# A change to a kernel

A Trainium2 kernel in raw Bass. Each change is traced through the code before it is run; then its result is given, and at the end why.

## The inputs

From the reference program:

~~~python
kernel_name = 'mk_adj_resnorm_d1_adj_r2_3b1262'
_drawn_inputs = setup_inputs
def setup_inputs(seed: int=0):
    np.random.seed(seed)
    _w = jnp.asarray
    def _rec_inputs():
        import jax
        import jax.numpy as jnp
        _gk = jax.random.key(seed)
        x = -0.0002928 + 1 * jax.random.normal(jax.random.fold_in(_gk, 1), (16, 512, 256), jnp.float32)
        _w = (1.0 + jnp.arange(512, dtype=jnp.float32)) ** (-0.5)
        _w = _w / _w.mean()
        _pij = jnp.clip(0.015625 * _w[:, None] * _w[None, :], 0.0, 1.0)
        _a = jax.random.uniform(jax.random.fold_in(_gk, 2), (16, 512, 512)) < _pij
        _a = jnp.logical_or(_a, jnp.swapaxes(_a, -1, -2))
        _a = jnp.logical_or(_a, jnp.eye(512, dtype=bool))
        _af = _a.astype(jnp.float32)
        _af = _af * jax.random.uniform(jax.random.fold_in(_gk, 3), (16, 512, 512), jnp.float32, 0.05, 1)
        adj = _af
        return (x, adj)
    x, adj = _rec_inputs()
    def _L0_gnn_setup():
        import jax, jax.numpy as jnp
        import numpy as np
        B, N, DIN, DOUT, K = (4, 1024, 256, 256, 3)
        key = jax.random.key(seed)
        ks = jax.random.split(key, 8)
        X = jax.random.normal(ks[0], (B, N, DIN), dtype=jnp.float32)
        A = jax.random.uniform(ks[1], (B, N, N), dtype=jnp.float32)
        Wv = jax.random.normal(ks[2], (DIN, DOUT), dtype=jnp.float32) * 0.02
        bv = jax.random.normal(ks[3], (DOUT,), dtype=jnp.float32) * 0.02
        aw = jax.random.normal(ks[4], (2 * DOUT, 1), dtype=jnp.float32) * 0.05
        ab = jax.random.normal(ks[5], (1,), dtype=jnp.float32) * 0.05
        Wk = jax.random.normal(ks[6], (K, DIN, DOUT), dtype=jnp.float32) * 0.02
        bk = jax.random.normal(ks[7], (K, DOUT), dtype=jnp.float32) * 0.02
        return {'X': X, 'A': A, 'Wv': Wv, 'bv': bv, 'aw': aw, 'ab': ab, 'Wk': Wk, 'bk': bk}
    _L0_gnn_all = _L0_gnn_setup()
    _L0_gnn_in = {k: v for k, v in _L0_gnn_all.items() if k in ('Wv', 'bv', 'aw', 'ab', 'Wk', 'bk')}
    del _L0_gnn_all
    return {'x': x, 'adj': adj, 'L0_gnn_Wv': _L0_gnn_in['Wv'], 'L0_gnn_bv': _L0_gnn_in['bv'], 'L0_gnn_aw': _L0_gnn_in['aw'], 'L0_gnn_ab': _L0_gnn_in['ab'], 'L0_gnn_Wk': _L0_gnn_in['Wk'], 'L0_gnn_bk': _L0_gnn_in['bk']}
def setup_inputs(seed=0):
    import zlib
    import numpy as np
    out = dict(_drawn_inputs(seed))
    spreads = {}
    factors = {'L0_gnn_Wv': 4.355, 'L0_gnn_bv': 23.591, 'L0_gnn_aw': 4.428}
    for name, (base, spread) in spreads.items():
        noise = np.random.default_rng([zlib.crc32(name.encode()), seed]).standard_normal(out[name].shape)
        drawn = base * np.exp(spread * noise) if base else spread * noise
        out[name] = jnp.asarray(drawn.astype(out[name].dtype))
    for name, factor in factors.items():
        out[name] = (out[name] * factor).astype(out[name].dtype)
    return out
~~~

## The kernel

This version passes the check below. Parts that the changes do not touch are left out, as marked.

~~~python
from contextlib import ExitStack
import concourse.bass as bass
from concourse import mybir
ALU = mybir.AluOpType
ACT = mybir.ActivationFunctionType
F32 = mybir.dt.float32
F32R = mybir.dt.float32r
P = 128
ROWSUM_EPS = 1e-12
LN_EPS = 1e-5
PAR = 2
WARM_UP = 22
SQUARE = 32
def build(nc, xT, adjT, x, WvT, a_bv, Wk, bk, si_row, out):
    G, N, D = x.shape
    NB = N // P
    KB = D // P
    STEPS = Wk.shape[0]
    assert NB == 4 and KB == 2 and STEPS == 3 and G % 2 == 0 and G >= 8
    HD = D // 2
    PW = HD + 2
    CW = D + PW
    SC = D + HD
    WA = 2 * D
    U1 = D + 2
    PAIR = NB // 2
    HALF = N // 2
# ... lines 28 to 36 stand in the diff
        return g4 - 4 * PAR + n
    with ExitStack() as ctx:
        def sb(name, shape, dt=F32):
# ... lines 40 to 55 left out
        bias_row = sb("bias_row", [P, 2, PW])
        ident = sb("ident", [P, P])
        xT_raw = sb("xT_raw", [P, KB, N])
# ... lines 59 to 64 left out
        x_in = sb("x_in", [P, NB, D])
        c_one = [sb(f"c_one{u}", [P, NB, CW]) for u in range(PAR)]
        c_two = sb("c_two", [P, NB, CW])
        snap = [sb(f"snap{r}", [P, CW]) for r in range(2)]
        u_two = [sb(f"u_two{r}", [P, CW]) for r in range(2)]
        g0s = [sb(f"g0s{u}", [P, NB, 2, PW]) for u in range(PAR)]
        factors = [sb(f"factors{u}", [P, NB, 2]) for u in range(PAR)]
# ... lines 72 to 98 left out
        res_t = sb("res", [P, NB, D])
        t_raw = c_two
        x1_raw = s_raw[:, :, :].rearrange("p (k q) n -> p k (q n)", k=KB)
        h = w_raw[:, :, :, :].rearrange("p k h c -> p (k h c)")[:, 0:NB * D].rearrange("p (b d) -> p b d", b=NB)
        y_last = s_raw
        x_last = xT_raw[:, :, :].rearrange("p k (b d) -> p (k b) d", d=D)
        res_last = adj_in[0][:, 0:2, :].rearrange("p k (b d) -> p (k b) d", d=D)
# ... lines 106 to 111 stand in the diff
            return s_lo[0] if is_last(g4) else v_lo_t
        def y_of(g4):
            return y_last if is_last(g4) else y_t
        def x_in_of(g4):
            return x_last if is_last(g4) else x_in
# ... lines 117 to 130 left out
        xT_loaded = [sem(f"xT_loaded{u}") for u in range(PAR)]
        adj_loaded = [sem(f"adj_loaded{u}") for u in range(PAR)]
        x_loaded = sem("x_loaded")
        stored = sem("stored")
# ... lines 135 to 150 left out
        x_split = sem("x_split")
        s_summed = sem("s_summed")
# ... lines 153 to 172 left out
        g2_ready = sem("g2_ready")
        g0s_ready = sem("g0s_ready")
        z_done = sem("z_done")
        si_turned = sem("si_turned")
        si_row_stored = sem("si_row_stored")
        si_spread = sem("si_spread")
        factors_done = sem("factors_done")
        ones_ready = sem("ones_ready")
        exp_done = sem("exp_done")
# ... lines 182 to 191 left out
        h_done = sem("h_done")
# ... lines 193 to 198 left out
        res_ready = sem("res_ready")
# ... lines 200 to 205 left out
        last_stored = sem("last_stored")
        last_x_loaded = sem("last_x_loaded")
        block = ctx.enter_context(nc.Block())
        LAST = G - 1
        LOOP_FROM, LOOP_TO = 3, G - 5
        PAIR4 = 4 * PAR
        def loads(g4, u):
            return 2 * g4 + 16 - 8 * u
        @block.sync
        def _(sp):
# ... lines 216 to 232 stand in the diff
                sp.wait_ge(si_turned, g4)
                sp.dma_start(row_of, si_turn[0:P:SQUARE // NB, :]).then_inc(si_row_stored, 16)
                sp.wait_ge(si_row_stored, 4 * g4)
                if not isinstance(g4, int) or g4 > 4:
                    sp.wait_ge(exp_done, g4)
                sp.dma_start(si_wide[:, :], si_row.to_broadcast([P, N])).then_inc(si_spread, 16)
# ... lines 239 to 243 left out
            sp.dma_start(xT_raw[:, :, HALF:N], xT_of[0, 0][:, :, HALF:N]).then_inc(xT_loaded[0], 16)
            sp.wait_ge(zeroed, 1)
            sp.dma_start(bias_parts[0:STEPS, :, 0:HD], bk.rearrange("s (h n) -> s h n", h=2)).then_inc(rows_loaded, 16)
            load_xT(0, 4, 1, first=True)
            load_adj(0, 0, 0)
            load_adj(0, 4, 1)
# ... lines 250 to 279 stand in the diff
        def _(pool):
            nc.gpsimd.memset(bias_parts[:, :, :], 0.0).then_inc(zeroed, 1)
# ... lines 282 to 315 left out
            def sum_x(g4, u):
# ... lines 317 to 354 left out
            def low_g2(g4, u, half):
                rows = slice(2 * half, 2 * half + 2)
                pool.wait_ge(g2h_ready, fast(g4, 4 - 2 * half))
                nc.gpsimd.tensor_tensor(g2_lo[u][:, rows, :], c_two[:, rows, 0:D], g2_hi[u][:, rows, 0:D].bitcast(F32),
                                        ALU.subtract).then_inc(g2_ready, 2)
# ... lines 360 to 366 left out
            def norm(g4, half):
                rows = slice(2 * half, 2 * half + 2)
                n = done(g4, 2 * half + 2)
                pool.wait_ge(dev_done, n)
                nc.gpsimd.tensor_scalar(var_eps[:, rows], dev_sum[:, rows], 1.0 / D, LN_EPS, ALU.mult, ALU.add)\
                    .then_inc(eps_done, 2)
                if half == 0 and (not isinstance(g4, int) or g4 > 0):
                    pool.wait_ge(res_ready, g4)
                pool.wait_ge(eps_done, n)
                nc.gpsimd.tensor_tensor(rstd[:, rows], var_eps[:, rows], minus_half[:, :], ALU.pow)\
                    .then_inc(rstd_done, 2)
                pool.wait_ge(mean_done, n)
                pool.wait_ge(rstd_done, n)
                nc.gpsimd.tensor_tensor(shift[:, rows], minus_mean[:, rows], rstd[:, rows], ALU.mult)\
                    .then_inc(norm_ready, 2)
            sum_weights()
            low_x(4, 1)
            sum_x(8, 0)
# ... lines 385 to 400 stand in the diff
                low_g2(g4 + 8, u, 1)
# ... lines 402 to 410 stand in the diff
            with pool.Fori(4 * LOOP_FROM, 4 * LOOP_TO, PAIR4) as pair4:
# ... lines 412 to 418 stand in the diff
            mean(LAST4 - 8, 1)
            norm(LAST4 - 8, 0)
            norm(LAST4 - 8, 1)
            for half in range(2):
                mean(LAST4 - 4, half)
                norm(LAST4 - 4, half)
# ... lines 425 to 441 left out
        def _(pe):
            def products_a(g4, u, blocks, k_tiles=range(KB)):
                for b in blocks:
                    if isinstance(g4, int) and g4 == LAST4 and b < 2:
                        pe.wait_ge(c21_done, fast(LAST4, 2 * b - 2))
                        pe.wait_ge(x_split, done(LAST4, 4))
                    elif b >= 2 or g4 >= 4:
                        pe.wait_ge(g2_ready, done(g4, b - 1))
                    rows = slice(b * P, (b + 1) * P)
                    for k in k_tiles:
                        bank = ps_a[:, b % 2, :].rearrange("p (h d) -> p h d", h=2)
                        nc.tensor.matmul(bank, xT_hi[u][:, k, rows], w_hi[:, k, :, 0:D], start=k == 0, stop=False)
                        nc.tensor.matmul(bank, xT_hi[u][:, k, rows], w_lo[:, k, :, 0:D], start=False, stop=False)
                        end = nc.tensor.matmul(bank, xT_lo[u][:, k, rows], w_hi[:, k, :, 0:D], start=False,
                                               stop=k == KB - 1)
                    if KB - 1 in k_tiles:
                        end.then_inc(wa_done, 1)
            def products_b(g4, u, b, start=False):
                if g4 == 0 and b % 2 == 0:
                    pe.wait_ge(x_split, done(g4, b + 2))
                elif b == 0:
                    pe.wait_ge(x_split, done(g4, 4))
                if g4 == LAST4 and b < 2:
                    pe.wait_ge(c12_done, fast(LAST4, 2 * b - 2))
                elif g4 == LAST4:
                    pe.wait_ge(g0s_ready, done(g4, b - 1))
                elif g4 > 0:
                    pe.wait_ge(g0s_ready, done(g4, b - 3))
                rows = slice(b * P, (b + 1) * P)
                bank = (ps_u[:, b, 0:2 * PW] if start else ps_b[:, b % 2, 0:2 * PW]).rearrange("p (h c) -> p h c", h=2)
# ... lines 472 to 481 left out
            def m1(g4, u, r):
                if r == 0:
                    pe.wait_ge(x_split, done(g4, 4))
                if isinstance(g4, int) and g4 == 8:
                    pe.wait_ge(g2_ready, done(4, 3 + r))
                else:
                    pe.wait_ge(c21_done, fast(g4, 2 * r - 2))
                three(ps_a[:, r, 0:CW], quarter(xT_hi[u], 0, 0, r), quarter(xT_lo[u], 0, 0, r), w_hi[:, 0, 0, :],
# ... lines 490 to 495 stand in the diff
                three(ps_b[:, r, 0:CW], quarter(xT_hi[u], 0, 1, r), quarter(xT_lo[u], 0, 1, r), w_hi[:, 1, 0, :],
                      w_lo[:, 1, 0, :], start=True).then_inc(m2_done, 2)
            def m6(g4, u, r):
                if r == 0:
                    pe.wait_ge(s_ready, fast(g4, 4))
                    if isinstance(g4, int) and g4 == 8:
                        pe.wait_ge(t_ready, 4)
                pe.wait_ge(snap1_ready, fast(g4, 2 * r + 2))
                three(ps_a[:, r, 0:CW], combo(s_hi[u], 1, r), combo(s_lo[u], 1, r), t_hi[:, 1, :], t_lo[:, 1, :])\
                    .then_inc(m6_done, 2)
            def m5(g4, u, r):
                pe.wait_ge(c11_done, fast(g4, 2 * r + 2))
                three(ps_b[:, r, 0:CW], combo(s_hi[u], 0, r), combo(s_lo[u], 0, r), t_hi[:, 0, :], t_lo[:, 0, :],
                      start=True).then_inc(m5_done, 2)
            def m7(g4, u, r):
                pe.wait_ge(snap2_ready, fast(g4, 2 * r + 2))
                three(ps_a[:, r, 0:CW], combo(s_hi[u], 2, r), combo(s_lo[u], 2, r), t_hi[:, 2, :], t_lo[:, 2, :])\
                    .then_inc(m7_done, 2)
            def m4(g4, u, r):
                pe.wait_ge(snap3_ready, fast(g4, 2 * r + 2))
                three(ps_a[:, r, 0:CW], quarter(xT_hi[u], 1, 1, r), quarter(xT_lo[u], 1, 1, r), t_hi[:, 3, :],
                      t_lo[:, 3, :]).then_inc(m4_done, 2)
            def m3(g4, u, r):
                pe.wait_ge(c22_done, fast(g4, 2 * r + 2))
                three(ps_b[:, r, 0:CW], combo(s_hi[u], 3, r), combo(s_lo[u], 3, r), w_hi[:, 1, 1, :], w_lo[:, 1, 1, :])\
                    .then_inc(m3_done, 2)
            def spread_first_si():
                pe.wait_ge(g0s_ready, 4)
# ... lines 524 to 527 left out
            def apply_1(g4, u, b, sources=range(NB), bank=None):
# ... lines 529 to 534 left out
                bank = ps_u[:, b, :] if bank is None else bank
                blockwise = isinstance(g4, int) and g4 in (0, 4, LAST4)
# ... lines 537 to 551 left out
            def apply_2(g4, u, b, sources=range(NB)):
                pe.wait_ge(v_ready, done(g4, max(sources) + 1))
                bank = ps_u[:, b, 0:D]
                cols = slice(b * P, (b + 1) * P)
                v_hi, v_lo = v_hi_of(g4), v_lo_of(g4)
                for j in sources:
                    nc.tensor.matmul(bank, al_hi[u][:, j, cols], v_hi[:, j, :], start=j == 0, stop=False)
                    nc.tensor.matmul(bank, al_hi[u][:, j, cols], v_lo[:, j, :], start=False, stop=False)
                    end = nc.tensor.matmul(bank, al_lo[u][:, j, cols], v_hi[:, j, :], start=False,
                                           stop=j == NB - 1)
                if NB - 1 in sources:
                    end.then_inc(t2_done, 1)
            ALL = range(NB)
# ... lines 565 to 612 left out
            for b in ALL:
                apply_1(0, 0, b, sources=ALL[:2])
            for b in ALL:
                apply_1(0, 0, b, sources=ALL[2:])
            def both(m, g4, u):
                m(g4, u, 0)
# ... lines 619 to 630 stand in the diff
            apply_1(4, 1, 0)
            both(m3, 8, 0)
            apply_1(4, 1, 1)
            apply_1(4, 1, 2)
            both(m1, 12, 1)
            apply_1(4, 1, 3)
            def step(g4, u, fast_next=True):
# ... lines 638 to 653 left out
            for g in range(1, LOOP_FROM):
                step(4 * g, g % 2)
            with pe.Fori(4 * LOOP_FROM, 4 * LOOP_TO, PAIR4) as pair4:
                step(pair4, 1)
                step(pair4 + 4, 0)
# ... lines 659 to 675 stand in the diff
                    apply_2(ONE, 0, b, sources)
            free_banks = [ps_b[:, 0, :], ps_b[:, 1, :], ps_a[:, 0, :], ps_a[:, 1, :]]
            pe.wait_ge(g0s_ready, 4 * G)
            for sources in (ALL[:2], ALL[2:]):
                for b in ALL[:2]:
# ... lines 681 to 684 left out
            for b in ALL[:3]:
                pe.wait_ge(h_done, done(ONE, b + 1))
# ... lines 687 to 689 left out
            pe.wait_ge(h_done, done(ONE, 4))
            apply_2(LAST4, 1, 3)
        @block.scalar
        def _(act):
            def split_x(g4, u):
                act.wait_ge(xT_loaded[u], loads(g4, u))
                if g4 > 4:
                    act.wait_ge(m4_done, fast(g4, -4))
                nc.scalar.activation(xT_hi[u][:, :, :], x1_raw if g4 == 4 else xT_raw[:, :, :], ACT.Copy)\
                    .then_inc(xh_ready, 4)
            def split_quarters(g4, u):
                act.wait_ge(xT_loaded[u], loads(g4, u))
                if isinstance(g4, int) and g4 < 16:
                    act.wait_ge(wa_done, g4 - 4)
                else:
                    act.wait_ge(m4_done, fast(g4, -4))
                nc.scalar.activation(xT_hi[u][:, :, 0:HALF], xT_raw[:, :, 0:HALF], ACT.Copy).then_inc(xh_ready, 2)
                nc.scalar.activation(xT_hi[u][:, 1, HALF:N], xT_raw[:, 1, HALF:N], ACT.Copy).then_inc(xh_ready, 2)
            def split_sums(g4, u):
                act.wait_ge(s_summed, fast(g4, 4))
                if not isinstance(g4, int) or g4 >= 16:
                    act.wait_ge(m3_done, fast(g4, -4))
                nc.scalar.activation(s_hi[u][:, :, :], s_raw[:, :, :], ACT.Copy).then_inc(sh_ready, 4)
            def snap_1(g4, r):
                act.wait_ge(m1_done, fast(g4, 2 * r + 2))
                if not isinstance(g4, int) or g4 > 8:
                    act.wait_ge(c22_done, fast(g4, 2 * r - 2))
                nc.scalar.activation(snap[r][:, :], ps_a[:, r, 0:CW], ACT.Copy).then_inc(snap1_ready, 2)
            def snap_2(g4, r):
                act.wait_ge(m6_done, fast(g4, 2 * r + 2))
                if not isinstance(g4, int) or g4 > 8:
                    act.wait_ge(c12_done, fast(g4, 2 * r - 2))
                nc.scalar.activation(u_two[r][:, :], ps_a[:, r, 0:CW], ACT.Copy).then_inc(snap2_ready, 2)
            def snap_3(g4, r):
                act.wait_ge(m7_done, fast(g4, 2 * r + 2))
                act.wait_ge(c11_done, fast(g4, 2 * r + 2))
                nc.scalar.activation(snap[r][:, :], ps_a[:, r, 0:CW], ACT.Copy).then_inc(snap3_ready, 2)
            def leave_c21(g4, u, r):
                act.wait_ge(m4_done, fast(g4, 2 * r + 2))
                nc.scalar.activation(c_one[u][:, 2 + r, :], ps_a[:, r, 0:CW], ACT.Copy).then_inc(c21_done, 2)
            def g2_high(g4, u, half):
                act.wait_ge(c22_done if half else c12_done, fast(g4, 4))
                if half:
                    act.wait_ge(t1_done, done(g4, -4))
                rows = slice(2 * half, 2 * half + 2)
                nc.scalar.activation(g2_hi[u][:, rows, 0:D], c_two[:, rows, 0:D], ACT.Copy).then_inc(g2h_ready, 2)
            def leave_a(g4, u, b):
                act.wait_ge(wa_done, done(wa_base(g4), b + 1))
                if b == 0 and g4 >= 8:
                    act.wait_ge(t1_done, done(g4, -4))
                if b in (0, 2) and g4 >= 8:
                    act.wait_ge(v_done, done(g4, b - 6))
                nc.scalar.activation(g2_hi[u][:, b, 0:D], ps_a[:, b % 2, D:WA], ACT.Copy)
                nc.scalar.activation(c_one[u][:, b, 0:D], ps_a[:, b % 2, 0:D], ACT.Copy).then_inc(g1_ready, 1)
            def factor(g4, u):
# ... lines 745 to 751 stand in the diff
                if b == 0 and first:
                    act.wait_ge(z_done, 1)
                elif b == 0:
# ... lines 755 to 761 stand in the diff
                    act.wait_ge(t2_done, done(g4, -4))
                rows = slice(2 * half, 2 * half + 2)
                nc.scalar.activation(al_hi[u][:, rows, :], alpha[:, rows, :], ACT.Copy).then_inc(alh_ready, 2)
            def v_high(g4, u, half):
                act.wait_ge(v_done, done(g4, 2 * half + 2))
                if half == 0 and (not isinstance(g4, int) or LAST4 > g4 >= 4):
                    act.wait_ge(t2_done, done(g4, 0))
                rows = slice(2 * half, 2 * half + 2)
                nc.scalar.activation(v_hi_of(g4)[:, rows, :], v[:, rows, :], ACT.Copy).then_inc(vh_ready, 2)
            def deviation(g4, b):
                act.wait_ge(mean_done, done(g4, b + 1))
                if b == 0 and (not isinstance(g4, int) or g4 > 0):
                    act.wait_ge(stored, 4 * g4)
# ... lines 775 to 779 left out
            def normalise(g4, half):
                act.wait_ge(norm_ready, done(g4, 2 * half + 2))
# ... lines 782 to 794 stand in the diff
            act.dma_start(a_bv_sb[:, :, :], a_bv).then_inc(a_loaded, 16)
            act.dma_start(wvT[:, :, :], WvT).then_inc(v_loaded, 16)
            act.wait_ge(ident_ready, 1)
            nc.scalar.activation(warm[:, :], ident[:, 0:1], ACT.Exp)
            act.wait_ge(x0_loaded, 16)
            nc.scalar.activation(xT_hi[0][:, :, 0:HALF], xT_raw[:, :, 0:HALF], ACT.Copy).then_inc(xh_ready, 2)
# ... lines 801 to 806 left out
            nc.scalar.activation(xT_hi[0][:, :, HALF:N], xT_raw[:, :, HALF:N], ACT.Copy).then_inc(xh_ready, 2)
# ... lines 808 to 820 left out
            factor(4, 1)
            split_quarters(8, 0)
            split_sums(8, 0)
            act.wait_ge(t_summed, 4)
            nc.scalar.activation(t_hi[:, :, :], t_raw[:, :, :], ACT.Copy).then_inc(th_ready, 4)
# ... lines 826 to 836 stand in the diff
            alpha_high(4, 1, 0)
            alpha_high(4, 1, 1)
# ... lines 839 to 857 stand in the diff
                exponential(g4 + 4, 1 - u, 0)
                exponential(g4 + 4, 1 - u, 1)
                snap_3(g4 + 8, 0)
# ... lines 861 to 913 stand in the diff
            normalise(ONE, 0)
            deviations(ONE, 1)
            act.wait_ge(mean_done, LAST4 + 2)
            for b in range(2):
                nc.scalar.activation(res_last[:, b, :], y_last[:, b, :], ACT.Square, bias=last_minus_mean[:, b:b + 1],
                                     accum_out=dev_sum[:, b:b + 1]).then_inc(dev_done, 1)
            normalise(ONE, 1)
            act.wait_ge(norm_ready, LAST4 + 2)
            for b in range(2):
# ... lines 923 to 947 stand in the diff
                    scores = c_two[:, :, SC:SC + 1]
                nc.vector.transpose(si_turn[:, :].rearrange("p (b r) -> p b r", b=NB),
                                    scores.to_broadcast([P, NB, SQUARE // NB])).then_inc(si_turned, 4)
            def g2_low(g4, u, b):
                dve.wait_ge(g1_ready, done(g4 if g4 < 8 else 8, b + 1))
                if b == 0 and g4 >= 8:
                    dve.wait_ge(g2_ready, g4)
                nc.vector.tensor_tensor(g2_lo[u][:, b, :], ps_a[:, b % 2, D:WA], g2_hi[u][:, b, 0:D].bitcast(F32),
                                        ALU.subtract).then_inc(g2_ready, 1)
            def c11(g4, u, r):
                dve.wait_ge(m2_done, fast(g4, 2 * r + 2))
                dve.wait_ge(snap1_ready, fast(g4, 2 * r + 2))
                nc.vector.tensor_tensor(c_one[u][:, r, :], ps_b[:, r, 0:CW], snap[r][:, :], ALU.add).then_inc(c11_done, 2)
            def c22(g4, u, r):
                dve.wait_ge(m5_done, fast(g4, 2 * r + 2))
                dve.wait_ge(snap3_ready, fast(g4, 2 * r + 2))
                if r == 0 and (not isinstance(g4, int) or g4 > 8):
                    dve.wait_ge(g2_ready, g4)
                    dve.wait_ge(g0s_ready, g4)
                nc.vector.tensor_tensor(c_two[:, 2 + r, :], ps_b[:, r, 0:CW], snap[r][:, :], ALU.add)\
                    .then_inc(c22_done, 2)
            def c12(g4, u, r):
                dve.wait_ge(m3_done, fast(g4, 2 * r + 2))
                dve.wait_ge(snap2_ready, fast(g4, 2 * r + 2))
                nc.vector.tensor_tensor(c_two[:, r, :], ps_b[:, r, 0:CW], u_two[r][:, :], ALU.add).then_inc(c12_done, 2)
            def times_adj(g4, u, half):
                dve.wait_ge(exp_done, done(g4, 2 * half + 2))
                if half == 0:
                    dve.wait_ge(factors_done, done(g4, 4))
                    dve.wait_ge(adj_loaded[u], loads(g4, u))
                for b in (2 * half, 2 * half + 1):
                    nc.vector.scalar_tensor_tensor(alpha[:, b, :], alpha[:, b, :], factors[u][:, b, 0:1],
                                                   adj_in[u][:, b, :], ALU.max, ALU.mult).then_inc(alpha_done, 1)
            def alpha_low(g4, u, half):
                dve.wait_ge(alh_ready, done(g4, 2 * half + 2))
                rows = slice(2 * half, 2 * half + 2)
                nc.vector.tensor_tensor(al_lo[u][:, rows, :], alpha[:, rows, :], al_hi[u][:, rows, :].bitcast(F32),
                                        ALU.subtract).then_inc(al_ready, 2)
            def row_sums(g4, u, half, banks=None):
# ... lines 987 to 989 left out
                nc.vector.scalar_tensor_tensor(denom[:, rows], factors[u][:, rows, 1], ROWSUM_EPS, banks[:, :, D],
                                               ALU.mult, ALU.add).then_inc(denom_done, 2)
# ... lines 992 to 995 left out
            def combine(g4, u, half, banks=None):
                dve.wait_ge(rcp_done, done(g4, 2 * half + 2))
                banks = ps_u[:, 2 * half:2 * half + 2, :] if banks is None else banks
                for b in range(2 * half, 2 * half + 2):
                    nc.vector.scalar_tensor_tensor(v[:, b, :], banks[:, b % 2, 0:D], rcp[u][:, b:b + 1],
                                                   c_one[u][:, b, 0:D], ALU.mult, ALU.add).then_inc(v_done, 1)
# ... lines 1002 to 1005 left out
                                        v_hi_of(g4)[:, rows, :].bitcast(F32), ALU.subtract).then_inc(v_ready, 2)
            def hidden(g4, u, b):
# ... lines 1008 to 1014 stand in the diff
                    if is_last(g4):
                        dve.wait_ge(last_x_loaded, 16)
                    else:
# ... lines 1018 to 1025 stand in the diff
                nodes = slice(half * HALF, (half + 1) * HALF)
                dve.wait_ge(xh_ready, 2 * half + 2)
                nc.vector.tensor_tensor(xT_lo[0][:, :, nodes], xT_raw[:, :, nodes],
                                        xT_hi[0][:, :, nodes].bitcast(F32), ALU.subtract).then_inc(x_split, 2)
# ... lines 1030 to 1041 left out
            for a, scale in enumerate((1.0, -1.0)):
                nc.vector.tensor_scalar(w_raw[:, :, a, SC],
                                        ps_b[:, 1, 0:2 * KB].rearrange("p (k a) -> p k a", a=2)[:, :, a], scale, None,
                                        ALU.mult).then_inc(setup, 1)
            dve.wait_ge(a_loaded, 16)
            dve.wait_ge(zeroed, 1)
            nc.vector.tensor_tensor(a_sum[:, :], a_bv_sb[:, :, 0], a_bv_sb[:, :, 1], ALU.add).then_inc(parts_ready, 1)
            dve.wait_ge(parts_ready, 1)
            nc.vector.tensor_tensor(a_sum[:, :], a_sum[:, :], a_bv_sb[:, :, 2], ALU.mult).then_inc(parts_ready, 1)
            dve.wait_ge(parts_ready, 2)
            nc.vector.scalar_tensor_tensor(bias_parts[:, 0, HD:HD + 1], a_sum[:, 0:1], a_sum[:, 1:2],
                                           a_bv_sb[:, 0, 3:4], ALU.add, ALU.add).then_inc(parts_ready, 1)
# ... lines 1054 to 1079 left out
            g2_low(4, 1, 0)
            row_sums(0, 0, 1)
            invert(0, 0, 1)
            combine(0, 0, 1)
# ... lines 1084 to 1093 stand in the diff
            c11(8, 0, 0)
            c11(8, 0, 1)
            hidden(0, 0, 1)
            alpha_low(4, 1, 1)
# ... lines 1098 to 1111 left out
            def step(g4, u):
# ... lines 1113 to 1118 left out
                v_low(g4, u, 1)
                times_adj(g4 + 4, 1 - u, 0)
                c22(g4 + 8, u, 0)
# ... lines 1122 to 1135 stand in the diff
                invert(g4 + 4, 1 - u, 0)
                combine(g4 + 4, 1 - u, 0)
            for g in range(1, LOOP_FROM):
                step(4 * g, g % 2)
            with dve.Fori(4 * LOOP_FROM, 4 * LOOP_TO, PAIR4) as pair4:
                step(pair4, 1)
                step(pair4 + 4, 0)
            for g in range(LOOP_TO, G - 3):
                step(4 * g, g % 2)
            TWO, ONE = LAST4 - 8, LAST4 - 4
# ... lines 1146 to 1183 stand in the diff
                hidden(ONE, 0, b)
            residual(ONE, 0)
            residual(ONE, 1)
# ... lines 1187 to 1197 left out
            def last_residual(b):
                dve.wait_ge(h_done, done(LAST4, b + 1))
# ... lines 1200 to 1230 left out
def kernel(x, adj, L0_gnn_Wv, L0_gnn_bv, L0_gnn_aw, L0_gnn_ab, L0_gnn_Wk, L0_gnn_bk):
# ... lines 1232 to 1235 left out
    G, N, D = x.shape
    NB, KB = N // P, D // P
# ... lines 1238 to 1251 left out
    si_row = nc.dram_tensor("si_row", [1, N], F32, kind="Internal").ap()
# ... lines 1253 to 1255 left out
~~~

## The check

Each version is built for the chip and then run in the instruction-level simulator with its race detector on. The run must end, and the outputs must be finite and agree with the reference within bounds. A version can fail by a data race, a semaphore race, a deadlock, NaN or inf, wrong values, a read of memory that it has not written, or a refusal by the build. The simulator fills memory that was never written with NaN and refuses most reads of bytes that still belong to an earlier tile.

## Change 1, to the kernel above

~~~diff
--- before.py
+++ after.py
@@ -28,9 +28,9 @@
     QUADS = 4
     xT_of = xT.rearrange("(q u) p k n -> q u p k n", u=PAR)
     adjT_of = adjT.rearrange("(q u) p b n -> q u p b n", u=PAR)
-    x_of = x.rearrange("g (p b) d -> g p (b d)", b=NB)
+    x_of = x.rearrange("(q u) (p b) d -> q u p (b d)", u=PAR, b=NB)
     row_of = si_row.rearrange("o (b q f) -> q (o b) f", b=NB, f=SQUARE)
-    out_of = out.rearrange("g (p b) d -> g p (b d)", b=NB)
+    out_of = out.rearrange("(q u) (p b) d -> q u p (b d)", u=PAR, b=NB)
     def done(g4, n):
         return g4 + n
     def fast(g4, n):
@@ -106,6 +106,8 @@
         LAST4 = 4 * (G - 1)
         def is_last(g4):
             return isinstance(g4, int) and g4 == LAST4
+        def g0_of(g4, u):
+            return c_two[:, :, 0:2 * PW].rearrange("p b (h c) -> p b h c", h=2) if is_last(g4) else g0s[u]
         def v_hi_of(g4):
             return s_hi[0] if is_last(g4) else v_hi_t
         def v_lo_of(g4):
@@ -216,17 +218,15 @@
             def load_xT(q, g4, u, first=False):
                 if not first:
                     sp.wait_ge(x_split, 4 if isinstance(g4, int) and g4 == 8 else g4)
-                    if not isinstance(g4, int) or g4 > 8:
-                        sp.wait_ge(s_summed, fast(g4, 0))
                 sp.dma_start(x1_raw if first else xT_raw[:, :, :], xT_of[q, u]).then_inc(xT_loaded[u], 16)
             def load_adj(q, g4, u):
                 if not isinstance(g4, int) or g4 >= 8:
                     sp.wait_ge(alpha_done, done(g4, -4))
                 sp.dma_start(adj_in[u][:, :, :], adjT_of[q, u]).then_inc(adj_loaded[u], 16)
-            def load_x(g, g4):
+            def load_x(q, g4, u):
                 if not isinstance(g4, int) or g4 > 0:
                     sp.wait_ge(y_done, done(g4, 0))
-                sp.dma_start(x_in[:, :, :].rearrange("p b d -> p (b d)"), x_of[g]).then_inc(x_loaded, 16)
+                sp.dma_start(x_in[:, :, :].rearrange("p b d -> p (b d)"), x_of[q, u]).then_inc(x_loaded, 16)
             def load_w(k, h2, loaded):
                 sp.dma_start(w_raw[:, :, h2, 0:D], Wk[k].rearrange("(k p) n -> p k n", p=P)).then_inc(loaded, 16)
             def spread_si(g4):
@@ -250,30 +250,32 @@
             load_xT(1, 8, 0)
             load_adj(1, 8, 0)
             spread_si(4)
-            load_x(0, 0)
+            load_x(0, 0, 0)
             load_xT(1, 12, 1)
-            def step(g, q3, q4, g4, u, xT_next=True):
-                load_adj(q3, g4 + 12, 1 - u)
+            def step(q1, q3, q4, g4, u, xT_next=True):
                 if xT_next:
                     load_xT(q4, g4 + 16, u)
+                load_adj(q3, g4 + 12, 1 - u)
                 spread_si(g4 + 8)
-                load_x(g + 1, g4 + 4)
+                load_x(q1, g4 + 4, 1 - u)
+            def single(g, xT_next=True):
+                step((g + 1) // PAR, (g + 3) // PAR, (g + 4) // PAR, 4 * g, g % PAR, xT_next)
             for g in range(LOOP_FROM):
-                step(g, (g + 3) // 2, (g + 4) // 2, 4 * g, g % 2)
-            with sp.Fori(LOOP_FROM, LOOP_TO, PAR) as g:
-                step(g, (g + 3) // 2, (g + 4) // 2, 4 * g, 1)
-                step(g + 1, (g + 4) // 2, (g + 5) // 2, 4 * g + 4, 0)
+                single(g)
+            with sp.Fori(LOOP_FROM // PAR, LOOP_TO // PAR, 1) as q:
+                step(q + 1, q + 2, q + 2, 8 * q + 4, 1)
+                step(q + 1, q + 2, q + 3, 8 * q + 8, 0)
             for g in range(LOOP_TO, G - 3):
-                step(g, (g + 3) // 2, (g + 4) // 2, 4 * g, g % 2, xT_next=g + 4 < G)
+                single(g, xT_next=g + 4 < G)
             sp.wait_ge(x_split, done(LAST4, 4))
-            sp.dma_start(xT_raw[:, :, :].rearrange("p k n -> p (k n)"), x_of[LAST]).then_inc(last_x_loaded, 16)
+            sp.dma_start(xT_raw[:, :, :].rearrange("p k n -> p (k n)"), x_of[LAST // PAR, 1]).then_inc(last_x_loaded, 16)
             spread_si(LAST4)
-            load_x(G - 2, LAST4 - 4)
+            load_x(LAST // PAR, LAST4 - 4, 0)
             sp.wait_ge(res_ready, LAST4)
-            sp.dma_start(out_of[G - 2], res_t[:, :, :].rearrange("p b d -> p (b d)")).then_inc(last_stored, 16)
+            sp.dma_start(out_of[LAST // PAR, 0], res_t[:, :, :].rearrange("p b d -> p (b d)")).then_inc(last_stored, 16)
             for n in (2, 3):
                 sp.wait_ge(last_block, n - 1)
-                sp.dma_start(out_of[LAST][:, n * D:(n + 1) * D], res_last[:, n, :]).then_inc(last_stored, 16)
+                sp.dma_start(out_of[LAST // PAR, 1][:, n * D:(n + 1) * D], res_last[:, n, :]).then_inc(last_stored, 16)
             sp.wait_ge(stored, 16 * (G - 2))
             sp.wait_ge(last_stored, 64)
         @block.gpsimd
@@ -385,16 +387,18 @@
             low_quarters(8, 0)
             low_weights()
             low_sums(8, 0)
-            def step(g4, u, first=False, std_next=False):
-                if not std_next:
+            def step(g4, u, first=False, block_next=False, sums_ahead=True):
+                if first:
                     sum_x(g4 + 12, 1 - u)
-                if not first:
-                    norm(g4 - 4, 0)
-                if std_next:
+                if block_next:
                     low_x(g4 + 12, 1 - u)
                 else:
                     low_quarters(g4 + 12, 1 - u)
                     low_sums(g4 + 12, 1 - u)
+                if not first:
+                    norm(g4 - 4, 0)
+                if sums_ahead:
+                    sum_x(g4 + 16, u)
                 if not first:
                     norm(g4 - 4, 1)
                 add_bias(g4 + 8, u, 0, 0)
@@ -402,9 +406,9 @@
                 add_bias(g4 + 8, u, 1, 0)
                 add_bias(g4 + 8, u, 1, 1)
                 add_bias(g4 + 8, u, 0, 1)
-                low_g2(g4 + 8, u, 0)
                 mean(g4, 0)
                 mean(g4, 1)
+                low_g2(g4 + 8, u, 0)
             step(0, 0, first=True)
             for g in range(1, LOOP_FROM):
                 step(4 * g, g % 2)
@@ -412,7 +416,7 @@
                 step(pair4, 1)
                 step(pair4 + 4, 0)
             for g in range(LOOP_TO, G - 3):
-                step(4 * g, g % 2, std_next=g == G - 4)
+                step(4 * g, g % 2, block_next=g == G - 4, sums_ahead=g < G - 5)
             norm(LAST4 - 12, 0)
             norm(LAST4 - 12, 1)
             mean(LAST4 - 8, 0)
@@ -490,6 +494,7 @@
                       w_lo[:, 0, 0, :], start=True).then_inc(m1_done, 2)
             def m2(g4, u, r):
                 if isinstance(g4, int) and g4 == 8:
+                    pe.wait_ge(x_split, 12)
                     pe.wait_ge(exp_done, 4)
                 else:
                     pe.wait_ge(c12_done, fast(g4, 2 * r - 2))
@@ -619,12 +624,12 @@
                 m(g4, u, 1)
             products_a(4, 1, ALL[1:])
             apply_2(0, 0, 0)
+            both(m2, 8, 0)
             both(m1, 8, 0)
-            both(m2, 8, 0)
             apply_2(0, 0, 1)
             both(m6, 8, 0)
+            apply_2(0, 0, 2)
             both(m5, 8, 0)
-            apply_2(0, 0, 2)
             both(m7, 8, 0)
             apply_2(0, 0, 3)
             both(m4, 8, 0)
@@ -659,17 +664,17 @@
             for g in range(LOOP_TO, G - 3):
                 step(4 * g, g % 2, fast_next=g < G - 4)
             TWO, ONE = LAST4 - 8, LAST4 - 4
-            products_a(LAST4, 1, ALL[:2])
             products_b(LAST4, 1, 0)
             products_b(LAST4, 1, 1)
-            apply_2(TWO, 1, 0)
-            apply_2(TWO, 1, 1)
+            products_a(LAST4, 1, [0])
             products_b(LAST4, 1, 2)
-            apply_2(TWO, 1, 2)
             products_b(LAST4, 1, 3)
-            apply_2(TWO, 1, 3)
             for b in ALL:
+                apply_2(TWO, 1, b)
+            for b in ALL[:3]:
                 apply_1(ONE, 0, b)
+            products_a(LAST4, 1, [1])
+            apply_1(ONE, 0, 3)
             products_a(LAST4, 1, ALL[2:])
             for sources in (ALL[:2], ALL[2:]):
                 for b in ALL[:3]:
@@ -745,7 +750,7 @@
                 act.wait_ge(g0s_ready, done(g4, 4))
                 if not isinstance(g4, int) or g4 >= 8:
                     act.wait_ge(denom_done, done(g4, -4))
-                nc.scalar.activation(factors[u][:, :, :], g0s[u][:, :, :, HD], ACT.Exp, scale=0.2)\
+                nc.scalar.activation(factors[u][:, :, :], g0_of(g4, u)[:, :, :, HD], ACT.Exp, scale=0.2)\
                     .then_inc(factors_done, 4)
             def exponential(g4, u, b):
                 first = isinstance(g4, int) and g4 == 0
@@ -755,7 +760,7 @@
                     act.wait_ge(si_spread, 4 * g4)
                     act.wait_ge(al_ready, g4)
                 nc.scalar.activation(alpha[:, b, :], ps_b[:, 0, :] if first else si_wide[:, :], ACT.Exp, scale=-0.8,
-                                     bias=g0s[u][:, b, 0, HD:HD + 1]).then_inc(exp_done, 1)
+                                     bias=g0_of(g4, u)[:, b, 0, HD:HD + 1]).then_inc(exp_done, 1)
             def alpha_high(g4, u, half):
                 act.wait_ge(alpha_done, done(g4, 2 * half + 2))
                 if half == 0 and (not isinstance(g4, int) or g4 >= 8):
@@ -782,13 +787,13 @@
                 for b in range(2 * half, 2 * half + 2):
                     nc.scalar.activation(res_t[:, b, :], y_t[:, b, :], ACT.Identity, bias=shift[:, b:b + 1],
                                          scale=rstd[:, b:b + 1]).then_inc(res_ready, 1)
-            def store(g, g4):
+            def store(q, g4, u):
                 act.wait_ge(res_ready, done(g4, 4))
-                act.dma_start(out_of[g], res_t[:, :, :].rearrange("p b d -> p (b d)")).then_inc(stored, 16)
-            def finish(g, g4):
+                act.dma_start(out_of[q, u], res_t[:, :, :].rearrange("p b d -> p (b d)")).then_inc(stored, 16)
+            def finish(q, g4, u):
                 normalise(g4, 0)
                 normalise(g4, 1)
-                store(g, g4)
+                store(q, g4, u)
             def wa_base(g4):
                 return g4 if g4 < 8 else 8
             act.dma_start(xT_raw[:, :, 0:HALF], xT_of[0, 0][:, :, 0:HALF]).then_inc(x0_loaded, 16)
@@ -826,11 +831,11 @@
             v_high(0, 0, 0)
             leave_a(4, 1, 1)
             v_high(0, 0, 1)
+            leave_a(4, 1, 2)
             exponential(4, 1, 0)
             exponential(4, 1, 1)
-            leave_a(4, 1, 2)
+            leave_a(4, 1, 3)
             exponential(4, 1, 2)
-            leave_a(4, 1, 3)
             exponential(4, 1, 3)
             snap_1(8, 0)
             snap_1(8, 1)
@@ -839,19 +844,21 @@
             split_quarters(12, 1)
             snap_2(8, 0)
             snap_2(8, 1)
+            split_sums(12, 1)
             snap_3(8, 0)
             snap_3(8, 1)
             g2_high(8, 0, 1)
             leave_c21(8, 0, 0)
             leave_c21(8, 0, 1)
-            split_sums(12, 1)
             g2_high(8, 0, 0)
+            split_quarters(16, 0)
+            split_sums(16, 0)
+            snap_1(12, 0)
+            snap_1(12, 1)
             factor(8, 0)
             deviations(0, 0)
-            def step(g, g4, u, std_next=False):
-                snap_1(g4 + 8, 0)
+            def step(q, g4, u, snap_next=True, fast_ahead=True, block_ahead=False):
                 v_high(g4, u, 0)
-                snap_1(g4 + 8, 1)
                 snap_2(g4 + 8, 0)
                 v_high(g4, u, 1)
                 snap_2(g4 + 8, 1)
@@ -861,53 +868,56 @@
                 snap_3(g4 + 8, 1)
                 exponential(g4 + 4, 1 - u, 2)
                 exponential(g4 + 4, 1 - u, 3)
-                if std_next:
-                    split_x(g4 + 12, 1 - u)
-                else:
-                    split_sums(g4 + 12, 1 - u)
+                alpha_high(g4 + 4, 1 - u, 0)
                 leave_c21(g4 + 8, u, 0)
                 leave_c21(g4 + 8, u, 1)
-                if not std_next:
-                    split_quarters(g4 + 12, 1 - u)
-                alpha_high(g4 + 4, 1 - u, 0)
-                g2_high(g4 + 8, u, 1)
                 alpha_high(g4 + 4, 1 - u, 1)
                 deviations(g4 - 4, 1)
+                normalise(g4 - 4, 0)
+                g2_high(g4 + 8, u, 1)
+                normalise(g4 - 4, 1)
+                store(q, g4 - 4, 1 - u)
                 g2_high(g4 + 8, u, 0)
-                finish(g - 1, g4 - 4)
+                if fast_ahead:
+                    split_quarters(g4 + 16, u)
+                    split_sums(g4 + 16, u)
+                if block_ahead:
+                    split_x(g4 + 16, u)
+                if snap_next:
+                    snap_1(g4 + 12, 0)
+                    snap_1(g4 + 12, 1)
                 factor(g4 + 8, u)
                 deviations(g4, 0)
             for g in range(1, LOOP_FROM):
-                step(g, 4 * g, g % 2)
-            with act.Fori(LOOP_FROM, LOOP_TO, PAR) as g:
-                step(g, 4 * g, 1)
-                step(g + 1, 4 * g + 4, 0)
+                step((g - 1) // PAR, 4 * g, g % PAR)
+            with act.Fori(LOOP_FROM // PAR, LOOP_TO // PAR, 1) as q:
+                step(q, 8 * q + 4, 1)
+                step(q, 8 * q + 8, 0)
             for g in range(LOOP_TO, G - 3):
-                step(g, 4 * g, g % 2, std_next=g == G - 4)
+                step((g - 1) // PAR, 4 * g, g % PAR, snap_next=g < G - 4, fast_ahead=g < G - 5, block_ahead=g == G - 5)
             TWO, ONE = LAST4 - 8, LAST4 - 4
+            v_high(TWO, 1, 0)
+            v_high(TWO, 1, 1)
             leave_a(LAST4, 1, 0)
-            v_high(TWO, 1, 0)
-            leave_a(LAST4, 1, 1)
-            v_high(TWO, 1, 1)
             for b in range(NB):
                 exponential(ONE, 0, b)
             alpha_high(ONE, 0, 0)
             alpha_high(ONE, 0, 1)
+            factor(LAST4, 1)
             deviations(TWO - 4, 1)
-            finish(G - 4, TWO - 4)
-            factor(LAST4, 1)
+            finish(LAST // PAR - 1, TWO - 4, 0)
+            for b in range(NB):
+                exponential(LAST4, 1, b)
+            leave_a(LAST4, 1, 1)
             deviations(TWO, 0)
             v_high(ONE, 0, 0)
             leave_a(LAST4, 1, 2)
             v_high(ONE, 0, 1)
-            exponential(LAST4, 1, 0)
             leave_a(LAST4, 1, 3)
-            for b in range(1, NB):
-                exponential(LAST4, 1, b)
             alpha_high(LAST4, 1, 0)
             alpha_high(LAST4, 1, 1)
             deviations(TWO, 1)
-            finish(G - 3, TWO)
+            finish(LAST // PAR - 1, TWO, 1)
             v_high(LAST4, 1, 0)
             deviations(ONE, 0)
             v_high(LAST4, 1, 1)
@@ -923,25 +933,24 @@
                 nc.scalar.activation(res_last[:, b, :], y_last[:, b, :], ACT.Identity, bias=last_shift[:, b:b + 1],
                                      scale=last_rstd[:, b:b + 1]).then_inc(res_ready, 1)
             act.wait_ge(res_ready, LAST4 + 2)
-            act.dma_start(out_of[LAST][:, 0:2 * D], res_last[:, 0:2, :].rearrange("p b d -> p (b d)"))\
+            act.dma_start(out_of[LAST // PAR, 1][:, 0:2 * D], res_last[:, 0:2, :].rearrange("p b d -> p (b d)"))\
                 .then_inc(last_stored, 16)
         @block.vector
         def _(dve):
             def leave_b(g4, u, b, start=False):
                 dve.wait_ge(wb_done, done(g4 if start else 8, b + 1))
-                if not start:
-                    dve.wait_ge(h_done, done(g4, b - 7))
-                    if b == 0:
-                        dve.wait_ge(g0s_ready, g4)
+                if not start and b == 0:
+                    dve.wait_ge(g2_ready, g4)
+                    dve.wait_ge(g0s_ready, g4)
                 bank = ps_u[:, b, 0:2 * PW] if start else ps_b[:, b % 2, 0:2 * PW]
-                nc.vector.tensor_tensor(g0s[u][:, b, :, :], bank.rearrange("p (h c) -> p h c", h=2), bias_row[:, :, :],
+                nc.vector.tensor_tensor(g0_of(g4, u)[:, b, :, :], bank.rearrange("p (h c) -> p h c", h=2), bias_row[:, :, :],
                                         ALU.add).then_inc(g0s_ready, 1)
             def turn_si(g4, u, blockwise=False):
                 if not isinstance(g4, int) or g4 >= 8:
                     dve.wait_ge(si_row_stored, 4 * g4 - 16)
                 if blockwise:
                     dve.wait_ge(g0s_ready, done(g4, 4))
-                    scores = g0s[u][:, :, 1, HD:HD + 1]
+                    scores = g0_of(g4, u)[:, :, 1, HD:HD + 1]
                 else:
                     dve.wait_ge(c22_done, fast(g4, 4))
                     dve.wait_ge(c12_done, fast(g4, 4))
@@ -1008,7 +1017,7 @@
                 dve.wait_ge(t2_done, done(g4, b + 1))
                 nc.vector.scalar_tensor_tensor(h[:, b, :].rearrange("p (h d) -> p h d", h=2),
                                                ps_u[:, b, 0:D].rearrange("p (h d) -> p h d", h=2), rcp[u][:, b:b + 1],
-                                               g0s[u][:, b, :, 0:HD], ALU.mult, ALU.add).then_inc(h_done, 1)
+                                               g0_of(g4, u)[:, b, :, 0:HD], ALU.mult, ALU.add).then_inc(h_done, 1)
             def residual(g4, b):
                 dve.wait_ge(h_done, done(g4, b + 1))
                 if b == 0:
@@ -1018,8 +1027,8 @@
                         dve.wait_ge(x_loaded, 4 * g4 + 16)
                     if not isinstance(g4, int) or g4 > 0:
                         dve.wait_ge(mean_done, g4)
-                        if not is_last(g4):
-                            dve.wait_ge(res_ready, g4)
+                if not is_last(g4) and (not isinstance(g4, int) or g4 > 0):
+                    dve.wait_ge(res_ready, done(g4, b - 3))
                 nc.vector.scalar_tensor_tensor(y_of(g4)[:, b, :], h[:, b, :], 0.0, x_in_of(g4)[:, b, :], ALU.max,
                                                ALU.add, accum_out=y_sum[:, b:b + 1]).then_inc(y_done, 1)
             def first_split(half):
@@ -1084,10 +1093,10 @@
             g2_low(4, 1, 1)
             v_low(0, 0, 0)
             v_low(0, 0, 1)
+            g2_low(4, 1, 2)
             times_adj(4, 1, 0)
-            g2_low(4, 1, 2)
+            g2_low(4, 1, 3)
             times_adj(4, 1, 1)
-            g2_low(4, 1, 3)
             dve.wait_ge(t_summed, 4)
             hidden(0, 0, 0)
             alpha_low(4, 1, 0)
@@ -1122,14 +1131,13 @@
                 c22(g4 + 8, u, 1)
                 hidden(g4, u, 0)
                 times_adj(g4 + 4, 1 - u, 1)
+                alpha_low(g4 + 4, 1 - u, 0)
                 c12(g4 + 8, u, 0)
                 c12(g4 + 8, u, 1)
                 turn_si(g4 + 8, u)
-                hidden(g4, u, 1)
-                alpha_low(g4 + 4, 1 - u, 0)
-                hidden(g4, u, 2)
                 alpha_low(g4 + 4, 1 - u, 1)
-                hidden(g4, u, 3)
+                for b in range(1, NB):
+                    hidden(g4, u, b)
                 for b in range(NB):
                     residual(g4, b)
                 row_sums(g4 + 4, 1 - u, 0)
@@ -1146,38 +1154,37 @@
             row_sums(TWO, 1, 1)
             invert(TWO, 1, 1)
             combine(TWO, 1, 1)
-            g2_low(LAST4, 1, 0)
+            leave_b(LAST4, 1, 0)
+            leave_b(LAST4, 1, 1)
             v_low(TWO, 1, 0)
             v_low(TWO, 1, 1)
-            g2_low(LAST4, 1, 1)
+            leave_b(LAST4, 1, 2)
+            leave_b(LAST4, 1, 3)
+            turn_si(LAST4, 1, blockwise=True)
+            g2_low(LAST4, 1, 0)
             times_adj(ONE, 0, 0)
             times_adj(ONE, 0, 1)
             hidden(TWO, 1, 0)
-            leave_b(LAST4, 1, 0)
             alpha_low(ONE, 0, 0)
             hidden(TWO, 1, 1)
-            leave_b(LAST4, 1, 1)
             alpha_low(ONE, 0, 1)
-            hidden(TWO, 1, 2)
-            leave_b(LAST4, 1, 2)
-            residual(TWO, 0)
-            hidden(TWO, 1, 3)
-            leave_b(LAST4, 1, 3)
-            turn_si(LAST4, 1, blockwise=True)
-            for b in range(1, NB):
+            for b in range(2, NB):
+                hidden(TWO, 1, b)
+            for b in range(NB):
                 residual(TWO, b)
+            times_adj(LAST4, 1, 0)
             row_sums(ONE, 0, 0)
             invert(ONE, 0, 0)
             combine(ONE, 0, 0)
+            g2_low(LAST4, 1, 1)
             row_sums(ONE, 0, 1)
             invert(ONE, 0, 1)
             combine(ONE, 0, 1)
             v_low(ONE, 0, 0)
             v_low(ONE, 0, 1)
             g2_low(LAST4, 1, 2)
-            times_adj(LAST4, 1, 0)
+            times_adj(LAST4, 1, 1)
             g2_low(LAST4, 1, 3)
-            times_adj(LAST4, 1, 1)
             alpha_low(LAST4, 1, 0)
             alpha_low(LAST4, 1, 1)
             for b in range(3):
~~~

### Trace

1. Hunks in order.
- Views: `x_of`, `out_of` become [q, u].
- `g0_of`: the last item's g0 lives in `c_two[:, :, 0:2*PW]`.
- sync: `load_xT` loses its `s_summed` wait, `load_xT` goes before `load_adj`, and the loop runs over q.
- gpsimd: `sum_x(g4+16)` is issued a step ahead, and the means precede `low_g2(...,0)`.
- tensor: m2(8) precedes m1(8) with a new `x_split` wait of 12; `apply_2(0,0,2)` precedes m5; the tail is reordered.
- scalar: splits and `snap_1` move to the end of the previous step, normalise is split up, `alpha_high` is earlier, the tail is reordered.
- vector: `leave_b` waits change, residual gets a per-block `res_ready` wait, alpha_low/hidden are reordered, and so is the tail.

2. Indices, G=16. Scalar loop q=1..4 gives g4=8q+4 (g=2q+1) and 8q+8 (g=2q+2), so g=3..10 as before. `store(q, g4-4, 1-u)` stores item 2q at [q,0] and item 2q+1 at [q,1]. Static g=1,2,11,12 give (0,0),(0,1),(5,0),(5,1): items 0,1,10,11. The tail stores item 12 at [6,0], 13 at [6,1], 14 at [7,0], 15 at [7,1]. Sync q=1: x item 4 is [2,0], adj item 6 is [3,0], xT item 7 is [3,1]; the second call gives x [2,1], adj [3,1], xT [4,0]. All agree with g+1, g+3, g+4.

3. Which items get sums? Step g sums item g+4 when g<11, so up to item 14. Item 12 is summed at g=8, item 15 never. Scalar `fast_ahead` has the same bound and `block_ahead` at g=11 splits item 15 whole. `snap_next` at g<12 reaches item 14. Pool's `block_next` at g=12 does `low_x(60)`. The sets match.

4. Can the xT DMA now overwrite `xT_raw` under `sum_x`? `load_xT(20)` waits `x_split` 20, supplied by low_quarters(16). Pool issues sum_x(16) in step 0 and low_quarters(16) in step 4. The Trainium skill's GPSIMD page has each core begin the next instruction only after finishing its share of the current one, and completion needs all eight. So low_quarters(16) complete implies every core's reads for sum_x(16) are over. Its caveat concerns a reader of another core's output, which this is not. Same for 12 (sum_x(8) before low_quarters(8)) and for 16. The bodies of both helpers are left out; the order of calls holds.

5. Does reading ahead deadlock at the start? Sync step 0: `load_xT(16)` waits `x_split` 16 from low_quarters(12), whose high part comes from `split_quarters(12,1)` (xT_loaded, wa_done 8). Pool step 0: sum_x(12), low_quarters(12), low_sums(12) needing split_sums(12), now ahead of snap_3(8), then sum_x(16) needing that load. Scalar split_quarters(16) waits m4_done 4 (item 8, already consumed by leave_c21); split_sums(16) waits m3_done 4 (needed already for g2_high(8,0,0) through c12). snap_1(12) waits m1(12), after apply_1(4,1,2), which rests on alpha_low(4) and hidden(0,..), none behind factor(8) or deviations(0,0). No cycle.

6. Steady state, g4=12. Scalar split_quarters(28) needs the sync load at step 12, preceded by load_x(12), which waits y_done 12, residual(8) of DVE step 8. residual(8,3) waits res_ready 8, from normalise(4) in scalar step 8, ahead of that step's splits. Pool norm(4,1) sits behind sum_x(24), whose load waits x_split 24 and load_x(8), that is residual(4). Each chain goes back one step. mean(12) before low_g2(20,0): residual(12) needs norm(8), ahead in Pool, and nothing of low_g2(20,0).

7. Buffers of early splits: xT_hi[u] last reader is m4(g4+8), waited for by fast(g4+16,-4)=g4+4, that item's full m4 count. s_hi: m3 with the same count. snap[r]: c22_done fast(g4+12,2r-2)=g4+2r+2, exactly c22(g4+8,r). ps_a: m6 waits snap1_ready.

8. DVE step: alpha_low(g4+4,0) now precedes c12. It needs alpha_high half 0, issued after the four exponentials, with times_adj half 0 earlier on DVE. alpha_low half 1 needs alpha_high half 1, behind leave_c21 (m4). Could PE hold m4 or m3 behind hidden(g4,1)? Lines 638 to 653 are left out. The old scalar order put alpha_high after leave_c21, and the old DVE order put both alpha_low calls after c12, so in that working order m4 and m3 could not sit behind apply_1(g4+4) on complete alpha. The new order only makes alpha ready earlier, and the moved hidden calls feed later apply_1. Closed.

9. Residual: `res_ready` done(g4,b-3)=g4-3+b means block b of the prior item was normalised, the last read of y_t[:,b]; its deviation is earlier on the same queue. y_sum is guarded by `mean_done` g4 at b=0. Blocks are disjoint. Closed.

10. m2(8) first: it reads xT_hi/lo[0], guarded by the new `x_split` 12, and writes ps_b after exp_done 4. m1(8) has its own waits, g2_ready 7 and 8. DVE g2_low(4,1,3) follows times_adj(4,1,0), needing exp_done 6; scalar does exp 0 and 1 before leave_a 3. apply_2(0,0,2) needs only v_ready 4, already needed by block 0.

11. `g0_of(60)`: 2*PW=260 columns fit in CW=386. Earlier c_two readers of item 14: low_g2 (g2_ready 60), add_bias (g0s_ready 60), g2_high (before low_g2 through g2h_ready), turn_si (g0s_ready 60 too: add_bias(56) waits h_done of hidden(48, 1) and hidden(48, 3), issued on DVE after turn_si(56)). leave_b waits both counts at b=0. g0s[1] is no longer written, so dropping the h_done wait is right. factor, exponential, turn_si, hidden all read by `g0_of`. Lines 1187 to 1197 and 1200 to 1230, with the final residuals, are left out.

12. Tail, LAST4=60. products_b 0,1 wait c12_done 50, 52, with item 14 ending at 52. products_a[0] waits c21_done 50. products_b 2,3 wait g0s_ready 61, 62, from DVE leave_b 0,1, ahead of v_low(TWO). Scalar does v_high(TWO) first, then leave_a 0 (wa_done 9, t1_done 56, v_done 54). g2_low(60,0) then times_adj(ONE); alpha_high(ONE) follows. apply_2(TWO) follows products_b 3; hidden(TWO,0), alpha_low, hidden 1, alpha_low give al_ready 60. exponential(60) waits that and si_spread 240, whose spread waits exp_done 60 (item 14, issued earlier). finish(item 12) precedes it, so residual(TWO) frees DVE for times_adj(60,0). leave_a 1 waits wa_done 10; PE issues products_a[1] after apply_1(ONE,2), needing hidden(TWO,2). products_a 2,3, which leave_a 2,3 wait for, find g2_ready 61, 62 from g2_low 0,1, neither behind them. No cycle.

13. alpha is one buffer: exponential(60) follows alpha_low(ONE) complete and both alpha_high(ONE). factors[1] waits denom_done 56, item 13, and exponential(TWO) is earlier. Last x into xT_raw waits x_split 64. Closed.

14. The riskiest access is the xT DMA without `s_summed`, closed by Pool's order of sum_x before low_quarters and the `x_split` wait; next is c_two reuse, closed by `dve.wait_ge(g2_ready, g4)` and `g0s_ready`. No fault follows from the printed lines; the left-out helper bodies leave some doubt. The forecast is a pass.

Verdict before the run: it passes the check (chance of passing: 77 in 100).

### Result

The version failed with a data race.

~~~text
RaceCondition: Single-core race (core 0)
WRITE(si_row) without proper synchronization with prior op READ(si_row) that updates si_spread to 224, but this WRITE only waited on si_spread >= 208. Both are SDMA packets (numbered per (queue, engine) ring, over the whole run, in the order their producers registered them): prior is packets on HWDGE queue of SP (qSPDynamicHW) engines 0,1,2,3,4,5,6,7,8,9,10,11,12,13,14,15 (#77 on engine 0); current is packets on HWDGE queue of SP (qSPDynamicHW) engines 0,1,2,3 (#80 on engine 0): the two DMAs spray these bytes over their engines differently (or the simulator does not know which engine moves whi [cut]
Prior Instruction I-200 :  SP DMACopy wait:S[exp_done]>=56 out=[dt.float32@si_wide_set:[[512, 128], [1, 512]]] in=[dt.float32@si_row_set:[[0, 128], [1, 512]]] queue=qSPDynamicHW mode=Copy oob_is_err=True cce_op=AluOpType.bypass single_packet=False ant_dge_precooked=True  update:S[si_spread]+=16
Current Instruction I-206 :  SP DMACopy wait:S[si_turned]>=60 out=[dt.float32@si_row_set:[[32, 4], [128, 4], [1, 32]]] in=[dt.float32@si_turn_set:[[256, 16], [1, 1], [1, 32]]] queue=qSPDynamicHW mode=Copy oob_is_err=True cce_op=AluOpType.bypass single_packet=False ant_dge_precooked=False  update:S[si_row_stored]+=16
Prior Instruction Traceback:
  File
~~~

## Why change 1 failed

Another version passed the same check. Against the failing version:

~~~diff
--- before.py
+++ after.py
@@ -230,6 +230,8 @@
             def load_w(k, h2, loaded):
                 sp.dma_start(w_raw[:, :, h2, 0:D], Wk[k].rearrange("(k p) n -> p k n", p=P)).then_inc(loaded, 16)
             def spread_si(g4):
+                if is_last(g4):
+                    sp.wait_ge(si_spread, 4 * g4 - 16)
                 sp.wait_ge(si_turned, g4)
                 sp.dma_start(row_of, si_turn[0:P:SQUARE // NB, :]).then_inc(si_row_stored, 16)
                 sp.wait_ge(si_row_stored, 4 * g4)
~~~

`spread_si(g4)` writes DRAM `si_row` and then reads it into `si_wide`. The message names the read for item 56, I-200, waiting `exp_done` >= 56 and raising `si_spread` to 224. Against it stands the write for item 60, I-206, which waits only `si_turned` >= 60. No direct wait in `spread_si` covers that reuse. It was ordered through the Vector engine: `turn_si(LAST4, ...)` stood after `times_adj(ONE, 0, 0)`, which waits `exp_done` 58, and `exponential(56)` waits `si_spread` 4 * 56 = 224. The change moves `turn_si(LAST4, 1, blockwise=True)` ahead of that call. The latest `times_adj` before it is then item 52's, which carries 4 * 52 = 208, the message's figure. In the steady step `turn_si(g4 + 8, u)` still follows `times_adj(g4 + 4, ...)`, so only the tail lost its order.

The repair's `sp.wait_ge(si_spread, 4 * g4 - 16)` for the last item waits for 224 directly, a cure. A chip could be harmed: the Trainium skill's DMA page says nothing orders DMAs across the 16 engines, and only the completion semaphore does. The read uses 16 engines and the write 4, so item 56 could get item 60's scores; not run.

The trace in hindsight. Step 12 went wrong. It followed the moved tail as a search for cycles, noting only "g2_low(60,0) then times_adj(ONE)" and, for `si_row`, that the "spread waits exp_done 60". That wait guards `si_wide`, and it comes after the write of `si_row`. Step 13 took up buffers with one copy, `alpha` among them, but left out `si_row`; step 11 checked `turn_si` only as a reader of `c_two`. What was assumed is that `si_turned` 60 still implied the earlier spread had landed. The diff prints `turn_si` moved above `times_adj(ONE, 0, 0)`, and `spread_si` prints no wait on `si_spread`; in `turn_si` the only wait that concerns `si_row` is `si_row_stored` 4 * 60 - 16 = 224, beside the `g0s_ready` wait for the scores, and it proves the earlier write, not the earlier read. Step 14 therefore ranked the wrong access as riskiest. The index and count arithmetic in steps 2, 3, 7 and 11 recounts correctly.

To carry over. When an instruction whose semaphore releases a DMA is moved ahead of others on its queue, list the waits it used to follow, and check that a DRAM scratch row the DMA overwrites is still ordered after the previous DMA's read of it, for instance by that read's completion semaphore, unless each byte is read and then overwritten by packets of one ring.
